# First hand-synchronised version of the fused layer: norm, depooling attention substitute, top-2 router and eight-expert FFN with split float32r matmuls

A Trainium2 kernel in raw Bass, reviewed for correctness before it was run.

## The reference

~~~python
import numpy as np
import jax
import jax.numpy as jnp
def _softmax(x, axis=-1):
    return jax.nn.softmax(x, axis=axis)
def _gelu(x):
    return jax.nn.gelu(x, approximate=True)
def _silu(x):
    return jax.nn.silu(x)
def _sigmoid(x):
    return jax.nn.sigmoid(x)
def _layernorm(x, axis=-1, eps=1e-05):
    m = jnp.mean(x, axis=axis, keepdims=True)
    v = jnp.var(x, axis=axis, keepdims=True)
    return (x - m) / jnp.sqrt(v + eps)
def _scatter_add(tgt, idx, src, axis=0):
    return tgt.at[idx].add(src)
def _segment_sum(src, seg, n):
    return jax.ops.segment_sum(src, seg, n)
kernel_name = 'mk_xattn_ffn_d1_seqx_r8_a1cd44'
def setup_inputs(seed: int=0):
    np.random.seed(seed)
    _w = jnp.asarray
    def _rec_inputs():
        import jax
        import jax.numpy as jnp
        _rk = jax.random.key(seed)
        x = -0.0003929 + 0.9999 * jax.random.normal(jax.random.fold_in(_rk, 1), (8, 128, 128), jnp.float32)
        _lenS = 128 - jax.random.randint(jax.random.fold_in(_rk, 7), (8,), 0, max(1, 128 // 4) + 1, jnp.int32)
        _lenS2 = 120 - jax.random.randint(jax.random.fold_in(_rk, 8), (8,), 0, max(1, 120 // 4) + 1, jnp.int32)
        _ctx_2048P = jax.random.normal(jax.random.fold_in(_rk, 11), (8, 16, 256), jnp.float32)
        _ctx_2048c = jax.random.dirichlet(jax.random.fold_in(_rk, 511), 0.3 * jnp.ones((16,), jnp.float32), (8, 120))
        _ctx_2048t = jnp.einsum('bsk,bkd->bsd', _ctx_2048c, _ctx_2048P)
        _ctx_2048t = _ctx_2048t * jax.lax.rsqrt(jnp.mean(jnp.square(_ctx_2048t)) + 1e-12) * 0.953939
        ctx_2048 = 4.13588e-05 + 0.999923 * (_ctx_2048t + 0.3 * jax.random.normal(jax.random.fold_in(_rk, 611), (8, 120, 256), jnp.float32))
        _validS = jnp.arange(128)[None, :] < _lenS[:, None]
        _validS2 = jnp.arange(120)[None, :] < _lenS2[:, None]
        _causal = jnp.tril(jnp.ones((128, 128), dtype=bool))
        mask_BxS2_if0 = jnp.where(jnp.ones((8, 120), dtype=bool), 4, 0).astype(jnp.int32)
        return (x, ctx_2048, mask_BxS2_if0)
    x, ctx_2048, mask_BxS2_if0 = _rec_inputs()
    def _L0_xattn_setup():
        import jax, jax.numpy as jnp
        import numpy as np
        B, L, P = (4, 512, 128)
        D_MODEL = 128
        D_GLOBAL = 256
        HEADDIM = 32
        EPSILON = 0.001
        RMS_EPS = 1e-05
        def rmsnorm(x, g, eps=RMS_EPS):
            var = jnp.mean(jnp.square(x), axis=-1, keepdims=True)
            return x * jax.lax.rsqrt(var + eps) * g
        def _hnet_depool(h, h_patch_full, patch_lens):
            h_patch = h_patch_full[..., :D_MODEL]
            bsz, plen = (h_patch.shape[0], h_patch.shape[1])
            seqlen = h.shape[1]
            logp = jnp.full((bsz, plen), -EPSILON, dtype=jnp.float32)
            bidx = jnp.cumsum(patch_lens, axis=1) - 1
            boundary_mask = jnp.zeros((bsz, seqlen), dtype=jnp.int32)
            boundary_mask = boundary_mask.at[jnp.arange(bsz)[:, None], bidx].set(1)
            dt = (-jnp.log(-jnp.expm1(logp))).astype(h_patch.dtype)
            x = h_patch / dt[..., None]
            n_heads = D_MODEL // HEADDIM
            A = -jnp.ones((n_heads,), dtype=jnp.float32)
            bcoef = jnp.exp(logp).astype(h_patch.dtype)
            x4 = x.reshape(bsz, plen, n_heads, HEADDIM)
            a = jnp.exp(dt[:, :, None] * A[None, None, :])
            u = (dt * bcoef)[:, :, None, None] * x4
            a_b = jnp.broadcast_to(a[..., None], u.shape)
            def comb(lft, rgt):
                aL, uL = lft
                aR, uR = rgt
                return (aL * aR, uL * aR + uR)
            _, s = jax.lax.associative_scan(comb, (a_b, u), axis=1)
            depool = s.reshape(bsz, plen, D_MODEL)
            plug = jnp.clip(jnp.cumsum(boundary_mask, axis=1) - 1, 0, plen - 1)
            depool_out = depool[jnp.arange(bsz)[:, None], plug]
            return depool_out + h
        key = jax.random.key(seed)
        k1, k2, k3, k4 = jax.random.split(key, 4)
        embeds = jax.random.normal(k1, (B, L, D_MODEL), dtype=jnp.float32)
        patch_embeds = jax.random.normal(k2, (B, P, D_GLOBAL), dtype=jnp.float32)
        patch_lens = jnp.full((B, P), L // P, dtype=jnp.int64)
        W_in = jax.random.normal(k3, (D_MODEL, D_MODEL), dtype=jnp.float32) * 0.02
        b_in = jnp.zeros((D_MODEL,), dtype=jnp.float32)
        g_res = jnp.ones((D_MODEL,), dtype=jnp.float32)
        g_init = jnp.ones((D_GLOBAL,), dtype=jnp.float32)
        return {'embeds': embeds, 'patch_embeds': patch_embeds, 'patch_lens': patch_lens, 'W_in': W_in, 'b_in': b_in, 'g_res': g_res, 'g_init': g_init}
    _L0_xattn_all = _L0_xattn_setup()
    _L0_xattn_in = {k: v for k, v in _L0_xattn_all.items() if k in ('W_in', 'b_in', 'g_res', 'g_init')}
    del _L0_xattn_all
    def _L0_ffn_setup():
        import jax, jax.numpy as jnp
        import numpy as np
        B, L, D, E, K, DFF = (2, 256, 128, 8, 2, 512)
        key = jax.random.key(seed)
        kx, kr, kg, ku, kd = jax.random.split(key, 5)
        scale = 0.02
        return {'x': jax.random.normal(kx, (B, L, D), dtype=jnp.float32), 'Wr': jax.random.normal(kr, (E, D), dtype=jnp.float32) * scale, 'Wg': jax.random.normal(kg, (E, DFF, D), dtype=jnp.float32) * scale, 'Wu': jax.random.normal(ku, (E, DFF, D), dtype=jnp.float32) * scale, 'Wd': jax.random.normal(kd, (E, D, DFF), dtype=jnp.float32) * scale}
    _L0_ffn_all = _L0_ffn_setup()
    _L0_ffn_in = {k: v for k, v in _L0_ffn_all.items() if k in ('Wr', 'Wg', 'Wu', 'Wd')}
    del _L0_ffn_all
    return {'x': x, 'ctx_2048': ctx_2048, 'mask_BxS2_if0': mask_BxS2_if0, 'L0_xattn_W_in': _L0_xattn_in['W_in'], 'L0_xattn_b_in': _L0_xattn_in['b_in'], 'L0_xattn_g_res': _L0_xattn_in['g_res'], 'L0_xattn_g_init': _L0_xattn_in['g_init'], 'L0_ffn_Wr': _L0_ffn_in['Wr'], 'L0_ffn_Wg': _L0_ffn_in['Wg'], 'L0_ffn_Wu': _L0_ffn_in['Wu'], 'L0_ffn_Wd': _L0_ffn_in['Wd']}
def reference(x, ctx_2048, mask_BxS2_if0, L0_xattn_W_in, L0_xattn_b_in, L0_xattn_g_res, L0_xattn_g_init, L0_ffn_Wr, L0_ffn_Wg, L0_ffn_Wu, L0_ffn_Wd):
    import jax
    import jax.numpy as jnp
    def _L0_xattn_ref(embeds, patch_embeds, patch_lens, W_in, b_in, g_res, g_init):
        import jax, jax.numpy as jnp
        import numpy as np
        B, L, P = (4, 512, 128)
        D_MODEL = 128
        D_GLOBAL = 256
        HEADDIM = 32
        EPSILON = 0.001
        RMS_EPS = 1e-05
        def rmsnorm(x, g, eps=RMS_EPS):
            var = jnp.mean(jnp.square(x), axis=-1, keepdims=True)
            return x * jax.lax.rsqrt(var + eps) * g
        def _hnet_depool(h, h_patch_full, patch_lens):
            h_patch = h_patch_full[..., :D_MODEL]
            bsz, plen = (h_patch.shape[0], h_patch.shape[1])
            seqlen = h.shape[1]
            logp = jnp.full((bsz, plen), -EPSILON, dtype=jnp.float32)
            bidx = jnp.cumsum(patch_lens, axis=1) - 1
            boundary_mask = jnp.zeros((bsz, seqlen), dtype=jnp.int32)
            boundary_mask = boundary_mask.at[jnp.arange(bsz)[:, None], bidx].set(1)
            dt = (-jnp.log(-jnp.expm1(logp))).astype(h_patch.dtype)
            x = h_patch / dt[..., None]
            n_heads = D_MODEL // HEADDIM
            A = -jnp.ones((n_heads,), dtype=jnp.float32)
            bcoef = jnp.exp(logp).astype(h_patch.dtype)
            x4 = x.reshape(bsz, plen, n_heads, HEADDIM)
            a = jnp.exp(dt[:, :, None] * A[None, None, :])
            u = (dt * bcoef)[:, :, None, None] * x4
            a_b = jnp.broadcast_to(a[..., None], u.shape)
            def comb(lft, rgt):
                aL, uL = lft
                aR, uR = rgt
                return (aL * aR, uL * aR + uR)
            _, s = jax.lax.associative_scan(comb, (a_b, u), axis=1)
            depool = s.reshape(bsz, plen, D_MODEL)
            plug = jnp.clip(jnp.cumsum(boundary_mask, axis=1) - 1, 0, plen - 1)
            depool_out = depool[jnp.arange(bsz)[:, None], plug]
            return depool_out + h
        h = rmsnorm(embeds, g_res)
        h = jnp.einsum('bld,ed->ble', h, W_in) + b_in
        h_patch = rmsnorm(patch_embeds, g_init)
        return _hnet_depool(h, h_patch, patch_lens)
    def _L0_ffn_ref(x, Wr, Wg, Wu, Wd):
        import jax, jax.numpy as jnp
        import numpy as np
        B, L, D, E, K, DFF = (2, 256, 128, 8, 2, 512)
        Bb, Ll, Dd = x.shape
        T = Bb * Ll
        xt = x.reshape(T, Dd)
        logits = jnp.einsum('td,ed->te', xt, Wr)
        scores = jax.nn.softmax(logits, axis=-1)
        k_scores, k_ids = jax.lax.top_k(scores, K)
        eps = jnp.finfo(x.dtype).eps
        k_w = k_scores / (k_scores.sum(axis=-1, keepdims=True) + eps)
        combine = jnp.sum(jax.nn.one_hot(k_ids, E, dtype=x.dtype) * k_w[..., None], axis=1)
        g = jnp.einsum('td,efd->etf', xt, Wg)
        u = jnp.einsum('td,efd->etf', xt, Wu)
        h = jax.nn.relu(g) * u
        out_e = jnp.einsum('etf,edf->etd', h, Wd)
        out = jnp.einsum('te,etd->td', combine, out_e)
        return out.reshape(Bb, Ll, Dd)
    x = x + _L0_xattn_ref(_layernorm(x, axis=-1), ctx_2048, mask_BxS2_if0, L0_xattn_W_in, L0_xattn_b_in, L0_xattn_g_res, L0_xattn_g_init)
    x = x + _L0_ffn_ref(_layernorm(x, axis=-1), L0_ffn_Wr, L0_ffn_Wg, L0_ffn_Wu, L0_ffn_Wd)
    return x
_drawn_inputs = setup_inputs
def setup_inputs(seed=0):
    import zlib
    import numpy as np
    out = dict(_drawn_inputs(seed))
    spreads = {'L0_xattn_b_in': (0.0, 0.1), 'L0_xattn_g_res': (1.0, 0.2), 'L0_xattn_g_init': (1.0, 0.2)}
    factors = {'L0_ffn_Wr': 8.0, 'L0_ffn_Wg': 8.0, 'L0_ffn_Wu': 7.189, 'L0_ffn_Wd': 7.136}
    for name, (base, spread) in spreads.items():
        noise = np.random.default_rng([zlib.crc32(name.encode()), seed]).standard_normal(out[name].shape)
        drawn = base * np.exp(spread * noise) if base else spread * noise
        out[name] = jnp.asarray(drawn.astype(out[name].dtype))
    for name, factor in factors.items():
        out[name] = (out[name] * factor).astype(out[name].dtype)
    return out
~~~

## The kernel

A first version; none has passed the check yet.

The kernel computes the whole layer on one core with five hand-written engine programs and counting semaphores. The depooling scan becomes a matmul with a constant decay matrix and a one-hot pick of the patch index. The layernorm and the RMS norm are folded into one power of the variance. The experts run densely over all tokens: each float32 operand is split into a float32r high and low part, three matmuls recover the precision, and the routing weight is folded into the "up" input. Experts stream through two weight slots, and the units of work are pipelined two deep across PE, ACT and DVE.

~~~python
from contextlib import ExitStack
import numpy as np
import concourse.bass as bass
from concourse import mybir
ALU = mybir.AluOpType
ACT = mybir.ActivationFunctionType
F32 = mybir.dt.float32
F32R = mybir.dt.float32r
BF16 = mybir.dt.bfloat16
I32 = mybir.dt.int32
AX_X = mybir.AxisListType.X
P = 128
B = 8
S = 128
D = 128
CW = 256
PL = 120
E = 8
F = 512
FC = F // P
HALVES = 2
HB = B // HALVES
HT = HB * S
UNITS = HALVES * FC
RING = 4
LAG = 2
LN_EPS = 1e-5
RMS_EPS = 1e-5
F32_EPS = float(np.finfo(np.float32).eps)
LOW = -3.0e38
C_ID, C_TRI, C_DECAY, C_T1 = 0, 128, 256, 384
C_P1, C_DESC, C_ONEHOT = 512, 513, 521
C_ALL = 585
def build(nc, x, ctx_in, mask_t, consts, rowsel, w_in_t, b_in, g_res, g_init, w_router_t, w_experts, out_t):
    with ExitStack() as stack:
        def sb(name, shape, dt=F32):
            return stack.enter_context(nc.sbuf_tensor(name, shape, dt))
        def psum(name):
            return stack.enter_context(nc.psum_tensor(name, [P, 512], F32))
        def sem(name):
            return stack.enter_context(nc.semaphore(name))
        ps_g = [psum(f"ps_g{i}") for i in range(2)]
        ps_u = [psum(f"ps_u{i}") for i in range(2)]
        ps_x = [psum(f"ps_x{i}") for i in range(2)]
        ps_out = [psum(f"ps_out{i}") for i in range(2)]
        x_sb = sb("x_sb", [P, B, D])
        xb_sb = sb("xb_sb", [P, B, D])
        ctx_sb = sb("ctx_sb", [PL, B, CW])
        ctx_sq = sb("ctx_sq", [PL, B, CW])
        ctx_g = sb("ctx_g", [PL, B, D])
        patch = sb("patch", [PL, B, D])
        ctx_ss = sb("ctx_ss", [PL, B])
        ctx_ms = sb("ctx_ms", [PL, B])
        ctx_rms = sb("ctx_rms", [PL, B])
        con = sb("con", [P, C_ALL])
        rowsel_f = sb("rowsel_f", [B, B * PL])
        rowsel_b = sb("rowsel_b", [B, B, PL], BF16)
        onehot_b = sb("onehot_b", [PL, B, B], BF16)
        w_in_sb = sb("w_in_sb", [P, D])
        w_in_g = sb("w_in_g", [P, D])
        g_res_sb = sb("g_res_sb", [P, 1])
        b_in_sb = sb("b_in_sb", [P, D])
        g_init_sb = sb("g_init_sb", [P, D])
        w_router = sb("w_router", [P, E])
        half_neg = sb("half_neg", [P, 8])
        mask_i = sb("mask_i", [PL, B], I32)
        mask_f = sb("mask_f", [PL, B])
        wrap = sb("wrap", [PL, B])
        bpos = sb("bpos", [PL, B])
        hit = sb("hit", [PL, B, S], BF16)
        bound = sb("bound", [B, S])
        ones_bs = sb("ones_bs", [B, S])
        plug = sb("plug", [B, S])
        plug_b = sb("plug_b", [B, S], BF16)
        pick = sb("pick", [PL, B * S])
        mix = sb("mix", [PL, B * S])
        stats = sb("stats", [P, 2, B, 6])
        mv = sb("mv", [P, 2, B, 2])
        var_e = sb("var_e", [P, 2, B])
        rstd = sb("rstd", [P, 2, B])
        xn = sb("xn", [P, B, D])
        xn_t = sb("xn_t", [P, B * S])
        x1 = sb("x1", [P, B, D])
        xr = sb("xr", [P, B, D])
        xr_t = sb("xr_t", [P, B * S])
        xr_hi = sb("xr_hi", [P, B * S], F32R)
        xr_lo = sb("xr_lo", [P, B * S], F32R)
        lg = sb("lg", [P, B, E])
        lg2 = sb("lg2", [P, B, E])
        top = sb("top", [P, 2, B])
        tie = sb("tie", [P, B, E])
        tie_m = sb("tie_m", [P, B])
        sel = sb("sel", [P, 2, B, E])
        both = sb("both", [P, B, E])
        lgm = sb("lgm", [P, B, E])
        ex = sb("ex", [P, B, E])
        exm = sb("exm", [P, B, E])
        z_all = sb("z_all", [P, B])
        z_top = sb("z_top", [P, B])
        den = sb("den", [P, B])
        rden = sb("rden", [P, B])
        weight = sb("weight", [P, E, B])
        xs = sb("xs", [P, 2, B, D])
        xs_hi = sb("xs_hi", [P, 2, B * S], F32R)
        xs_lo = sb("xs_lo", [P, 2, B * S], F32R)
        w_raw = sb("w_raw", [P, 2, 3 * F])
        w_hi = sb("w_hi", [P, 2, 3 * F], F32R)
        w_lo = sb("w_lo", [P, 2, 3 * F], F32R)
        relu_g = sb("relu_g", [P, 2, HT])
        hid = sb("hid", [P, 2, HT])
        hid_hi = sb("hid_hi", [P, RING, HT], F32R)
        hid_lo = sb("hid_lo", [P, RING, HT], F32R)
        zero_r = sb("zero_r", [P, HT], F32R)
        y_sb = sb("y_sb", [P, B * S])
        ident = con[:, C_ID:C_ID + P]
        tri = con[0:PL, C_TRI:C_TRI + PL]
        decay = con[0:PL, C_DECAY:C_DECAY + PL]
        t1 = con[0:PL, C_T1:C_T1 + S]
        p1 = con[0:PL, C_P1:C_P1 + 1]
        desc = con[:, C_DESC:C_DESC + E]
        x_in = [sem(f"x_in{i}") for i in range(2)]
        con_in = sem("con_in")
        rowsel_in = sem("rowsel_in")
        mask_in = sem("mask_in")
        ctx_in_s = sem("ctx_in_s")
        small_in = sem("small_in")
        ginit_in = sem("ginit_in")
        w_loaded = [sem(f"w_loaded{i}") for i in range(2)]
        stored = sem("stored")
        dve_step = sem("dve_step")
        pool_step = sem("pool_step")
        neg_ready = sem("neg_ready")
        zeros_ready = sem("zeros_ready")
        win_ready = sem("win_ready")
        xb_ready = sem("xb_ready")
        sel_consts = sem("sel_consts")
        ss_ready = sem("ss_ready")
        patch_ready = sem("patch_ready")
        maskf_ready = sem("maskf_ready")
        csum_ready = sem("csum_ready")
        hit_ready = sem("hit_ready")
        count_ready = sem("count_ready")
        plug_ready = sem("plug_ready")
        plug_bc = sem("plug_bc")
        pick_ready = sem("pick_ready")
        mix_ps = sem("mix_ps")
        mix_ready = sem("mix_ready")
        var_ready = sem("var_ready")
        rstd_ready = sem("rstd_ready")
        xn_ready = sem("xn_ready")
        xnt_ps = sem("xnt_ps")
        xnt_ready = sem("xnt_ready")
        attn_ps = sem("attn_ps")
        x1_ready = sem("x1_ready")
        xr_ready = sem("xr_ready")
        xrt_ps = sem("xrt_ps")
        xrt_ready = sem("xrt_ready")
        xrhi_ready = sem("xrhi_ready")
        xrlo_ready = sem("xrlo_ready")
        logits_ps = sem("logits_ps")
        lgm_ready = sem("lgm_ready")
        ex_ready = sem("ex_ready")
        weight_ready = sem("weight_ready")
        scaled = sem("scaled")
        scaled_ps = sem("scaled_ps")
        xshi_ready = sem("xshi_ready")
        xslo_ready = sem("xslo_ready")
        whi_ready = sem("whi_ready")
        wlo_ready = sem("wlo_ready")
        g_done = sem("g_done")
        u_done = sem("u_done")
        relu_done = sem("relu_done")
        hid_done = sem("hid_done")
        hidhi_done = sem("hidhi_done")
        hidlo_done = sem("hidlo_done")
        down_done = sem("down_done")
        out_done = sem("out_done")
        y_ready = sem("y_ready")
        def cols(h):
            return slice(h * HT, (h + 1) * HT)
        block = stack.enter_context(nc.Block())
        @block.sync
        def _(sp):
            xv = x.rearrange("b s d -> s b d")
            for h in range(HALVES):
                sp.dma_start(x_sb[:, h * HB:(h + 1) * HB, :], xv[:, h * HB:(h + 1) * HB, :]).then_inc(x_in[h], 16)
                if h == 0:
                    sp.dma_start(mask_i[:], mask_t).then_inc(mask_in, 16)
                    sp.dma_start(con[:], consts).then_inc(con_in, 16)
            sp.dma_start(rowsel_f[:], rowsel).then_inc(rowsel_in, 16)
            sp.dma_start(w_in_sb[:], w_in_t).then_inc(small_in, 16)
            sp.dma_start(g_res_sb[:], g_res).then_inc(small_in, 16)
            sp.dma_start(w_router[:], w_router_t).then_inc(small_in, 16)
            sp.dma_start(b_in_sb[:], b_in.to_broadcast([P, D])).then_inc(small_in, 16)
            for s in range(2):
                sp.dma_start(w_raw[:, s, :], w_experts[s]).then_inc(w_loaded[s], 16)
            with sp.Fori(0, E // 2 - 1) as i:
                e = i * 2
                for s in range(2):
                    sp.wait_ge(whi_ready, e + s + 1)
                    sp.wait_ge(wlo_ready, e + s + 1)
                    sp.dma_start(w_raw[:, s, :], w_experts[bass.ds(e + s + 2, 1)].rearrange("a p n -> (a p) n")
                                 ).then_inc(w_loaded[s], 16)
            for h in range(HALVES):
                sp.wait_ge(y_ready, h + 1)
                sp.dma_start(out_t[h], y_sb[:, cols(h)]).then_inc(stored, 16)
            sp.wait_ge(stored, 16 * HALVES)
        @block.gpsimd
        def _(pool):
            steps = [0]
            def chain(ins):
                steps[0] += 1
                ins.then_inc(pool_step, 1)
                pool.wait_ge(pool_step, steps[0])
            nc.gpsimd.memset(half_neg[:], -0.5).then_inc(neg_ready, 1)
            nc.gpsimd.memset(ones_bs[:], 1.0)
            nc.gpsimd.memset(zero_r[:].bitcast(F32), 0.0).then_inc(zeros_ready, 1)
            pool.wait_ge(con_in, 16)
            pool.wait_ge(rowsel_in, 16)
            nc.gpsimd.tensor_copy(onehot_b[:], con[0:PL, C_ONEHOT:C_ONEHOT + B * B].rearrange("p (b m) -> p b m", b=B))
            nc.gpsimd.tensor_copy(rowsel_b[:], rowsel_f[:].rearrange("q (b p) -> q b p", b=B)).then_inc(sel_consts, 1)
            pool.wait_ge(small_in, 64)
            nc.gpsimd.tensor_tensor(w_in_g[:], w_in_sb[:], g_res_sb[:].to_broadcast([P, D]), ALU.mult
                                    ).then_inc(win_ready, 1)
            pool.wait_ge(neg_ready, 1)
            def power(stage, h):
                pool.wait_ge(var_ready, HALVES * stage + h + 1)
                nc.gpsimd.tensor_tensor(rstd[:, stage, h * HB:(h + 1) * HB], var_e[:, stage, h * HB:(h + 1) * HB],
                                        half_neg[:, 0:HB], ALU.pow).then_inc(rstd_ready, 1)
            power(0, 0)
            power(0, 1)
            pool.wait_ge(x_in[0], 16)
            pool.wait_ge(x_in[1], 16)
            for h in range(HALVES):
                hb = slice(h * HB, (h + 1) * HB)
                nc.gpsimd.tensor_tensor(xb_sb[:, hb, :], x_sb[:, hb, :],
                                        b_in_sb[:].rearrange("p (a d) -> p a d", a=1).to_broadcast([P, HB, D]),
                                        ALU.add).then_inc(xb_ready, 1)
            pool.wait_ge(ctx_in_s, 16)
            pool.wait_ge(ginit_in, 16)
            nc.gpsimd.tensor_tensor(ctx_g[:], ctx_sb[:, :, 0:D],
                                    g_init_sb[0:PL, :].rearrange("p (a d) -> p a d", a=1).to_broadcast([PL, B, D]),
                                    ALU.mult)
            pool.wait_ge(ss_ready, B)
            chain(nc.gpsimd.tensor_scalar(ctx_ms[:], ctx_ss[:], 1.0 / CW, RMS_EPS, ALU.mult, ALU.add))
            chain(nc.gpsimd.tensor_tensor(ctx_rms[:], ctx_ms[:], half_neg[0:PL, 0:B], ALU.pow))
            nc.gpsimd.tensor_tensor(patch[:], ctx_g[:],
                                    ctx_rms[:].rearrange("p (b a) -> p b a", a=1).to_broadcast([PL, B, D]),
                                    ALU.mult).then_inc(patch_ready, 1)
            power(1, 0)
            power(1, 1)
            def split_weights(e, s):
                pool.wait_ge(whi_ready, e + 1)
                nc.gpsimd.tensor_tensor(w_lo[:, s, :], w_raw[:, s, :], w_hi[:, s, :].bitcast(F32), ALU.subtract
                                        ).then_inc(wlo_ready, 1)
            def scale_tokens(e, s):
                wcol = weight[:, e, :] if isinstance(e, int) else \
                    weight[:, bass.ds(e, 1), :].rearrange("p a b -> p (a b)")
                for h in range(HALVES):
                    hb = slice(h * HB, (h + 1) * HB)
                    nc.gpsimd.tensor_tensor(xs[:, s, hb, :], xr[:, hb, :],
                                            wcol[:, hb].rearrange("p (b a) -> p b a", a=1).to_broadcast([P, HB, D]),
                                            ALU.mult).then_inc(scaled, 1)
            split_weights(0, 0)
            split_weights(1, 1)
            pool.wait_ge(weight_ready, 1)
            scale_tokens(0, 0)
            scale_tokens(1, 1)
            with pool.Fori(1, E // 2) as i:
                e = i * 2
                for s in range(2):
                    pool.wait_ge(scaled_ps, HALVES * (e + s - 1))
                    scale_tokens(e + s, s)
                    split_weights(e + s, s)
        @block.scalar
        def _(act):
            act.dma_start(ctx_sb[:], ctx_in.rearrange("b p c -> p b c")).then_inc(ctx_in_s, 16)
            act.dma_start(g_init_sb[:], g_init.to_broadcast([P, D])).then_inc(ginit_in, 16)
            act.wait_ge(ctx_in_s, 16)
            for b in range(B):
                nc.scalar.activation(ctx_sq[:, b, :], ctx_sb[:, b, :], ACT.Square, accum_out=ctx_ss[:, b:b + 1]
                                     ).then_inc(ss_ready, 1)
            for h in range(HALVES):
                act.wait_ge(xnt_ps, h + 1)
                nc.scalar.activation(xn_t[:, cols(h)], ps_x[h][:], ACT.Copy).then_inc(xnt_ready, 1)
            for h in range(HALVES):
                act.wait_ge(mix_ps, h + 1)
                nc.scalar.activation(mix[:, cols(h)], ps_u[h][0:PL, :], ACT.Copy).then_inc(mix_ready, 1)
            def round_weights(e, s):
                act.wait_ge(w_loaded[s], 16 * (e // 2 + 1) if isinstance(e, int) else 8 * (e - s) + 16)
                nc.scalar.activation(w_hi[:, s, :], w_raw[:, s, :], ACT.Copy).then_inc(whi_ready, 1)
            for s in range(2):
                round_weights(s, s)
            for h in range(HALVES):
                act.wait_ge(xrt_ready, h + 1)
                nc.scalar.activation(xr_hi[:, cols(h)], xr_t[:, cols(h)], ACT.Copy).then_inc(xrhi_ready, 1)
            act.wait_ge(lgm_ready, 1)
            nc.scalar.activation(ex[:], lgm[:], ACT.Exp).then_inc(ex_ready, 1)
            def round_scaled(e, s, h):
                act.wait_ge(scaled_ps, HALVES * e + h + 1)
                nc.scalar.activation(xs_hi[:, s, cols(h)], ps_x[h][:], ACT.Copy).then_inc(xshi_ready, 1)
            for h in range(HALVES):
                round_scaled(0, 0, h)
            def unit(e, s, u, first):
                n = UNITS * e + u
                act.wait_ge(g_done, n + 1)
                if not (first and s == 0 and u < 2):
                    act.wait_ge(hid_done, n - 1)
                nc.scalar.activation(relu_g[:, u % 2, :], ps_g[u % 2][:], ACT.Relu).then_inc(relu_done, 1)
                act.wait_ge(hid_done, n + 1)
                if not (first and s == 0 and u < RING):
                    act.wait_ge(down_done, n - RING + 1)
                nc.scalar.activation(hid_hi[:, u % RING, :], hid[:, u % 2, :], ACT.Copy).then_inc(hidhi_done, 1)
            def pair(e, first, last):
                for s in range(2):
                    for u in range(UNITS):
                        unit(e + s, s, u, first)
                        if u == 2 and not (first and s == 0) and not (last and s == 1):
                            act.wait_ge(down_done, UNITS * (e + s))
                            round_weights(e + s + 1, 1 - s)
                        if u in (4, 6) and not (last and s == 1):
                            round_scaled(e + s + 1, 1 - s, (u - 4) // 2)
            pair(0, True, False)
            with act.Fori(1, E // 2 - 1) as i:
                pair(i * 2, False, False)
            pair(E - 2, False, True)
        @block.vector
        def _(dve):
            steps = [0]
            def chain(ins):
                steps[0] += 1
                ins.then_inc(dve_step, 1)
                dve.wait_ge(dve_step, steps[0])
            def moments(src, stage, h):
                for j in range(h * HB, (h + 1) * HB):
                    last = nc.vector.bn_stats(stats[:, stage, j, :], src[:, j, :])
                chain(last)
                for j in range(h * HB, (h + 1) * HB):
                    last = nc.vector.bn_aggr(mv[:, stage, j, :], stats[:, stage, j, :])
                chain(last)
                hb = slice(h * HB, (h + 1) * HB)
                scale, shift = (1.0 + RMS_EPS, RMS_EPS * LN_EPS) if stage == 0 else (1.0, LN_EPS)
                nc.vector.tensor_scalar(var_e[:, stage, hb], mv[:, stage, hb, 1], scale, shift, ALU.mult, ALU.add
                                        ).then_inc(var_ready, 1)
            def normalise(dst, src, stage, h, ready):
                dve.wait_ge(rstd_ready, HALVES * stage + h + 1)
                for j in range(h * HB, (h + 1) * HB):
                    last = nc.vector.tensor_scalar(dst[:, j, :], src[:, j, :], mv[:, stage, j, 0:1],
                                                   rstd[:, stage, j:j + 1], ALU.subtract, ALU.mult)
                last.then_inc(ready, 1)
            dve.wait_ge(mask_in, 16)
            nc.vector.tensor_copy(mask_f[:], mask_i[:]).then_inc(maskf_ready, 1)
            dve.wait_ge(x_in[0], 16)
            moments(x_sb, 0, 0)
            dve.wait_ge(csum_ready, 1)
            chain(nc.vector.tensor_scalar(wrap[:], ps_u[0][0:PL, 0:B], 0.5, float(S), ALU.is_lt, ALU.mult))
            chain(nc.vector.tensor_tensor(bpos[:], ps_u[0][0:PL, 0:B], wrap[:], ALU.add))
            nc.vector.tensor_tensor(hit[:], t1.rearrange("p (a t) -> p a t", a=1).to_broadcast([PL, B, S]),
                                    bpos[:].rearrange("p (b a) -> p b a", a=1).to_broadcast([PL, B, S]),
                                    ALU.is_equal).then_inc(hit_ready, 1)
            normalise(xn, x_sb, 0, 0, xn_ready)
            dve.wait_ge(count_ready, 1)
            chain(nc.vector.tensor_scalar(bound[:], ps_u[1][0:B, 0:S], 1.0, None, ALU.min))
            dve.wait_ge(zeros_ready, 1)
            chain(nc.vector.tensor_tensor_scan(plug[:], ones_bs[:], bound[:], 0.0, ALU.mult, ALU.add))
            nc.vector.tensor_scalar(plug_b[:], plug[:], 1.0, float(PL), ALU.max, ALU.min).then_inc(plug_ready, 1)
            dve.wait_ge(x_in[1], 16)
            moments(x_sb, 0, 1)
            normalise(xn, x_sb, 0, 1, xn_ready)
            for h in range(HALVES):
                dve.wait_ge(plug_bc, h + 1)
                nc.vector.tensor_scalar(pick[:, cols(h)], ps_out[h][0:PL, :], p1, None, ALU.is_equal
                                        ).then_inc(pick_ready, 1)
            for h in range(HALVES):
                hb = slice(h * HB, (h + 1) * HB)
                dve.wait_ge(attn_ps, h + 1)
                dve.wait_ge(xb_ready, h + 1)
                ins = nc.vector.tensor_tensor(x1[:, hb, :], xb_sb[:, hb, :],
                                              ps_g[h][:].rearrange("p (b d) -> p b d", b=HB), ALU.add)
                ins.then_inc(x1_ready, 1)
                dve.wait_ge(x1_ready, h + 1)
                moments(x1, 1, h)
                normalise(xr, x1, 1, h, xr_ready)
            for h in range(HALVES):
                dve.wait_ge(xrt_ps, h + 1)
                nc.vector.tensor_copy(xr_t[:, cols(h)], ps_x[h][:]).then_inc(xrt_ready, 1)
            for h in range(HALVES):
                dve.wait_ge(xrhi_ready, h + 1)
                dve.wait_ge(xrt_ready, h + 1)
                nc.vector.tensor_tensor(xr_lo[:, cols(h)], xr_t[:, cols(h)], xr_hi[:, cols(h)].bitcast(F32),
                                        ALU.subtract).then_inc(xrlo_ready, 1)
            dve.wait_ge(logits_ps, 1)
            chain(nc.vector.tensor_copy(lg[:], ps_u[0][:, 0:B * E].rearrange("p (b e) -> p b e", b=B)))
            descv = desc.rearrange("p (a e) -> p a e", a=1).to_broadcast([P, B, E])
            def wide(v):
                return v.rearrange("p (b a) -> p b a", a=1).to_broadcast([P, B, E])
            def first_max(src, k):
                chain(nc.vector.reduce_max(top[:, k, :], src[:], AX_X))
                chain(nc.vector.tensor_tensor(tie[:], src[:], wide(top[:, k, :]), ALU.is_equal))
                chain(nc.vector.tensor_tensor(tie[:], tie[:], descv, ALU.mult))
                chain(nc.vector.reduce_max(tie_m[:], tie[:], AX_X))
                chain(nc.vector.tensor_tensor(sel[:, k], descv, wide(tie_m[:]), ALU.is_equal))
            first_max(lg, 0)
            nc.vector.tensor_tensor(lgm[:], lg[:], wide(top[:, 0, :]), ALU.subtract).then_inc(lgm_ready, 1)
            chain(nc.vector.scalar_tensor_tensor(lg2[:], sel[:, 0], LOW, lg[:], ALU.mult, ALU.add))
            first_max(lg2, 1)
            chain(nc.vector.tensor_tensor(both[:], sel[:, 0], sel[:, 1], ALU.add))
            dve.wait_ge(ex_ready, 1)
            chain(nc.vector.tensor_tensor(exm[:], ex[:], both[:], ALU.mult))
            nc.vector.reduce_sum(z_all[:], ex[:], AX_X)
            chain(nc.vector.reduce_sum(z_top[:], exm[:], AX_X))
            chain(nc.vector.scalar_tensor_tensor(den[:], z_all[:], F32_EPS, z_top[:], ALU.mult, ALU.add))
            chain(nc.vector.reciprocal(rden[:], den[:]))
            nc.vector.tensor_tensor(weight[:].rearrange("p e b -> p b e"), exm[:], wide(rden[:]), ALU.mult
                                    ).then_inc(weight_ready, 1)
            def low_scaled(e, s, h):
                dve.wait_ge(xshi_ready, HALVES * e + h + 1)
                nc.vector.tensor_tensor(xs_lo[:, s, cols(h)], ps_x[h][:], xs_hi[:, s, cols(h)].bitcast(F32),
                                        ALU.subtract).then_inc(xslo_ready, 1)
            for h in range(HALVES):
                low_scaled(0, 0, h)
            def unit(e, s, u, first):
                n = UNITS * e + u
                dve.wait_ge(relu_done, n + 1)
                dve.wait_ge(u_done, n + 1)
                if not (first and s == 0 and u < 2):
                    dve.wait_ge(hidhi_done, n - 1)
                    dve.wait_ge(hidlo_done, n - 1)
                nc.vector.tensor_tensor(hid[:, u % 2, :], relu_g[:, u % 2, :], ps_u[u % 2][:], ALU.mult
                                        ).then_inc(hid_done, 1)
                dve.wait_ge(hidhi_done, n + 1)
                if not (first and s == 0 and u < RING):
                    dve.wait_ge(down_done, n - RING + 1)
                nc.vector.tensor_tensor(hid_lo[:, u % RING, :], hid[:, u % 2, :],
                                        hid_hi[:, u % RING, :].bitcast(F32), ALU.subtract).then_inc(hidlo_done, 1)
            def pair(e, first, last):
                for s in range(2):
                    for u in range(UNITS):
                        unit(e + s, s, u, first)
                        if u in (4, 6) and not (last and s == 1):
                            low_scaled(e + s + 1, 1 - s, (u - 4) // 2)
            pair(0, True, False)
            with dve.Fori(1, E // 2 - 1) as i:
                pair(i * 2, False, False)
            pair(E - 2, False, True)
            for h in range(HALVES):
                dve.wait_ge(out_done, h + 1)
                nc.vector.tensor_copy(y_sb[:, cols(h)], ps_out[h][:]).then_inc(y_ready, 1)
        @block.tensor
        def _(pe):
            pe.wait_ge(con_in, 16)
            pe.wait_ge(maskf_ready, 1)
            nc.tensor.matmul(ps_u[0][0:PL, 0:B], tri, mask_f[:], start=True, stop=True).then_inc(csum_ready, 1)
            pe.wait_ge(hit_ready, 1)
            pe.wait_ge(sel_consts, 1)
            for b in range(B):
                last = nc.tensor.matmul(ps_u[1][0:B, 0:S], onehot_b[:, b, :], hit[:, b, :],
                                        start=(b == 0), stop=(b == B - 1))
            last.then_inc(count_ready, 1)
            def transpose_half(src, dst, h, done):
                for j in range(HB):
                    last = nc.tensor.transpose(dst[:, j * S:(j + 1) * S], src[:, h * HB + j, :], ident)
                last.then_inc(done, 1)
            pe.wait_ge(xn_ready, 1)
            transpose_half(xn, ps_x[0], 0, xnt_ps)
            pe.wait_ge(plug_ready, 1)
            for h in range(HALVES):
                for j in range(HB):
                    last = nc.tensor.matmul(ps_out[h][0:PL, j * S:(j + 1) * S], rowsel_b[:, h * HB + j, :], plug_b[:],
                                            start=True, stop=True)
                last.then_inc(plug_bc, 1)
            pe.wait_ge(xn_ready, 2)
            transpose_half(xn, ps_x[1], 1, xnt_ps)
            for h in range(HALVES):
                pe.wait_ge(pick_ready, h + 1)
                nc.tensor.matmul(ps_u[h][0:PL, :], decay, pick[:, cols(h)], start=True, stop=True).then_inc(mix_ps, 1)
            pe.wait_ge(win_ready, 1)
            pe.wait_ge(patch_ready, 1)
            for h in range(HALVES):
                pe.wait_ge(xnt_ready, h + 1)
                pe.wait_ge(mix_ready, h + 1)
                for j in range(HB):
                    b = h * HB + j
                    o = ps_g[h][:, j * D:(j + 1) * D]
                    nc.tensor.matmul(o, xn_t[:, b * S:(b + 1) * S], w_in_g[:], start=True, stop=False)
                    last = nc.tensor.matmul(o, mix[:, b * S:(b + 1) * S], patch[:, b, :], start=False, stop=True)
                last.then_inc(attn_ps, 1)
            for h in range(HALVES):
                pe.wait_ge(x1_ready, h + 1)
                for j in range(HB):
                    nc.tensor.matmul(ps_out[h][:, j * S:(j + 1) * S], x1[:, h * HB + j, :], ident,
                                     start=(j == 0), stop=False, skip_group_check=True)
                pe.wait_ge(xr_ready, h + 1)
                transpose_half(xr, ps_x[h], h, xrt_ps)
            for h in range(HALVES):
                pe.wait_ge(xrt_ready, h + 1)
                for j in range(h * HB, (h + 1) * HB):
                    last = nc.tensor.matmul(ps_u[0][:, j * E:(j + 1) * E], xr_t[:, j * S:(j + 1) * S], w_router[:],
                                            start=True, stop=True)
            last.then_inc(logits_ps, 1)
            def transpose_scaled(e, s, h):
                pe.wait_ge(scaled, HALVES * e + h + 1)
                if isinstance(e, int) and e == 0:
                    pe.wait_ge(xrt_ready, h + 1)
                else:
                    pe.wait_ge(xslo_ready, HALVES * (e - 1) + h + 1)
                transpose_half(xs[:, s], ps_x[h], h, scaled_ps)
            for h in range(HALVES):
                transpose_scaled(0, 0, h)
            def three(o, w_h, w_l, v_h, v_l, start, stop):
                nc.tensor.matmul(o, w_h, v_h, start=start, stop=False, skip_group_check=True)
                nc.tensor.matmul(o, w_h, v_l, start=False, stop=False, skip_group_check=True)
                return nc.tensor.matmul(o, w_l, v_h, start=False, stop=stop, skip_group_check=True)
            def gate_up(e, s, u, first):
                h, fc = u // FC, u % FC
                n = UNITS * e + u
                if u == 0:
                    pe.wait_ge(wlo_ready, e + 1)
                    if first and s == 0:
                        pe.wait_ge(xrlo_ready, HALVES)
                if u % FC == 0:
                    pe.wait_ge(xslo_ready, HALVES * e + h + 1)
                if not (first and s == 0 and u < 2):
                    pe.wait_ge(relu_done, n - 1)
                c = slice(fc * P, (fc + 1) * P)
                three(ps_g[u % 2][:], w_hi[:, s, c], w_lo[:, s, c], xr_hi[:, cols(h)], xr_lo[:, cols(h)],
                      True, True).then_inc(g_done, 1)
                if not (first and s == 0 and u < 2):
                    pe.wait_ge(hid_done, n - 1)
                c = slice(F + fc * P, F + (fc + 1) * P)
                three(ps_u[u % 2][:], w_hi[:, s, c], w_lo[:, s, c], xs_hi[:, s, cols(h)], xs_lo[:, s, cols(h)],
                      True, True).then_inc(u_done, 1)
            def down(e, s, u, last):
                h, fc = u // FC, u % FC
                n = UNITS * e + u
                pe.wait_ge(hidhi_done, n + 1)
                pe.wait_ge(hidlo_done, n + 1)
                c = slice(2 * F + fc * D, 2 * F + (fc + 1) * D)
                end = last and s == 1 and fc == FC - 1
                ins = three(ps_out[h][:], w_hi[:, s, c], w_lo[:, s, c], hid_hi[:, u % RING, :], hid_lo[:, u % RING, :],
                            False, end)
                ins.then_inc(out_done if end else down_done, 1)
            def pair(e, first, last):
                for k in range(2 * UNITS):
                    s, u = k // UNITS, k % UNITS
                    a, v = (k + LAG) // UNITS, (k + LAG) % UNITS
                    if a < 2 or not last:
                        gate_up(e + a, a % 2, v, first and a < 2)
                    down(e + s, s, u, last)
                    if u in (2, 4) and not (last and s == 1):
                        transpose_scaled(e + s + 1, 1 - s, (u - 2) // 2)
            for u in range(LAG):
                gate_up(0, 0, u, True)
            pair(0, True, False)
            with pe.Fori(1, E // 2 - 1) as i:
                pair(i * 2, False, False)
            pair(E - 2, False, True)
    return nc
def constants():
    con = np.zeros((P, C_ALL), np.float32)
    i = np.arange(P)
    con[:, C_ID:C_ID + P] = np.eye(P)
    con[:, C_TRI:C_TRI + P] = i[:, None] <= i[None, :]
    logp = np.float64(np.float32(-0.001))
    decay = -np.expm1(logp)
    k = i[:, None] - i[None, :]
    con[:, C_DECAY:C_DECAY + P] = np.where(k >= 0, np.exp(logp) * decay ** np.maximum(k, 0), 0.0)
    con[:, C_T1:C_T1 + S] = np.arange(S) + 1
    con[:, C_P1] = i + 1
    con[:, C_DESC:C_DESC + E] = E - np.arange(E)
    con[:, C_ONEHOT:C_ONEHOT + B * B] = np.eye(B).reshape(-1)
    rows = np.repeat(np.eye(B), PL, axis=1).astype(np.float32)
    return con, rows
def kernel(x, ctx_2048, mask_BxS2_if0, L0_xattn_W_in, L0_xattn_b_in, L0_xattn_g_res, L0_xattn_g_init,
           L0_ffn_Wr, L0_ffn_Wg, L0_ffn_Wu, L0_ffn_Wd):
    import concourse.bacc as bacc
    from concourse.bass_utils import run_bass_kernel_spmd
    con, rows = constants()
    wg = np.asarray(L0_ffn_Wg).transpose(0, 2, 1)
    wu = np.asarray(L0_ffn_Wu).transpose(0, 2, 1)
    wd = np.asarray(L0_ffn_Wd).transpose(0, 2, 1).reshape(E, FC, P, D).transpose(0, 2, 1, 3).reshape(E, P, FC * D)
    arrays = {
        "x": np.asarray(x),
        "ctx": np.asarray(ctx_2048),
        "mask_t": np.asarray(mask_BxS2_if0).T,
        "consts": con,
        "rowsel": rows,
        "w_in_t": np.asarray(L0_xattn_W_in).T,
        "b_in": np.asarray(L0_xattn_b_in).reshape(1, D),
        "g_res": np.asarray(L0_xattn_g_res).reshape(D, 1),
        "g_init": np.asarray(L0_xattn_g_init)[:D].reshape(1, D),
        "w_router_t": np.asarray(L0_ffn_Wr).T,
        "w_experts": np.concatenate([wg, wu, wd], axis=2),
    }
    arrays = {k: np.ascontiguousarray(v) for k, v in arrays.items()}
    nc = bacc.Bacc("TRN2", target_bir_lowering=False, num_devices=1)
    args = [nc.dram_tensor(k, v.shape, mybir.dt.from_np(v.dtype), kind="ExternalInput").ap()
            for k, v in arrays.items()]
    out_t = nc.dram_tensor("out_t", (HALVES, D, HT), F32, kind="ExternalOutput").ap()
    build(nc, *args, out_t)
    r = run_bass_kernel_spmd(nc, [arrays], core_ids=[0])
    y = r.results[0]["out_t"]
    return np.ascontiguousarray(y.transpose(0, 2, 1).reshape(B, S, D))
~~~

## The check

The check is the build for the chip, then a run in the instruction-level simulator with its race detector on. The run must end, and the outputs must be finite and agree with the reference within bounds. The ways it can end:

A. it passes
B. a data race: two accesses to the same memory (SBUF, PSUM or DRAM) that nothing orders, a PSUM bank conflict among them
C. a semaphore race: a wait that different increments can meet, or an increment or clear that is not ordered with a wait and can change what the wait sees
D. deadlock or hang: instructions wait on each other for ever, whether the build finds the cycle, the simulator stops, or the run times out
E. NaN or inf turns up in an output or on the way
F. wrong values: finite, but they differ from the reference by more than the check allows
G. a read of memory that was never written or still holds another tile's data, or an access out of bounds
H. the build refuses the kernel: no space, an operand or instruction that the hardware rules do not allow, or a check of the builder such as low-precision accumulation
I. the chip stops the program with an error

## The review, before the run

**Space.** The eight `[P, 512]` F32 PSUM tensors take all eight banks. SBUF comes to about 180 KB per partition, led by `w_raw/w_hi/w_lo` at 36.9 KB, `xs*` at 24.6 KB and the `hid` rings at 16.4 KB. The Trainium skill's SBUF page gives about 208 KiB usable, so this fits.

**Weight slots.**
- SP reloads `w_raw[s]` after `whi_ready` and `wlo_ready` reach `e+s+1`, so both readers have finished.
- ACT's wait `8 * (e - s) + 16` gives 32 for expert 3 and 48 for expert 4. The integer form gives 32 for expert 2 and 64 for expert 7. All match the loads.
- `w_hi[1-s]` is overwritten after `down_done >= UNITS*(e+s)`, which means every down matmul of the previous user is done.
- Pool's earlier read of `w_hi` is covered because PE waited on `wlo_ready` first. Pool's write of `w_lo` inherits the order through `whi_ready`.

**Unit pipeline, n = 8e+u.**
- `ps_g` is reused after `relu_done >= n-1` and `ps_u` after `hid_done >= n-1`.
- `relu_g` waits on `hid_done >= n-1`. `hid` waits on both `hidhi_done` and `hidlo_done >= n-1`.
- Ring slots wait on `down_done >= n-3`. Eight units divide by `RING`, so slots stay aligned across experts.

**Last expert.** Units 59 and 63 increment `out_done` in place of `down_done`. Unit 63 waits for `down_done >= 60`, which only `down(60)` now supplies. PE issues `down(60)` before `gate_up(63)`, and it needs only unit 60 of ACT and DVE, so the wait is stricter but can be met.

**Scaled tokens.**
- Pool writes expert X after `scaled_ps >= 2(X-1)`, when expert X-2 is transposed.
- PE rewrites `ps_x[h]` after the previous `xslo_ready`. That also covers ACT's read, since DVE waited on `xshi_ready`.
- `xs_hi` and `xs_lo` are rewritten from unit 4 of the next expert. ACT and DVE have by then seen `g_done` and `u_done` of that expert, so PE is past the old reads.

**Cycles.** PE transposes after down 2 and 4; ACT rounds after units 4 and 6; PE needs the result at k = 6 and k = 10 of the same numbering. ACT's weight rounding after u = 2 needs the previous expert's downs and, through `w_loaded`, the slot's reload, which waits for `whi_ready` and `wlo_ready` of the slot's previous expert. No cycle appears.

**Prologue.**
- `var_ready` and `rstd_ready` run 1 to 4 in the same order on DVE and Pool.
- `ps_u[0]` passes from csum to mix, logits and gate-up. Each step is ordered by `hit_ready`/`pick_ready`, `mix_ready`, or `scaled` (through `weight_ready`).
- `small_in` is waited at 64, its full total.
- DVE read-after-write goes through `chain`, DVE's own wait on `x1_ready` or a cross-engine round trip, as the skill's VectorE page requires. `z_all` and `ctx_g` rely on a later instruction of the same engine completing in order.

**PSUM accumulation.** `ps_out[h]` starts with `start=(j == 0)`. By the PSUM page this clears the whole bank's bits, so j = 1..3 overwrite and all later downs add. No other matmul touches those banks afterwards.

**Mathematics.**
- The folded variance `v(1+eps)+eps*LN_EPS` is exact algebra.
- `decay[k,m]` is nonzero for k >= m, and `mix` is its product with the pick, giving `s[plug]`.
- Boundaries beyond 128 match no `t1`, as the reference drops them. A count of zero wraps by +128.
- Ties take the lowest index. `den = eps*z_all + z_top` matches the reference.
- The `wd` layout and the final transpose agree.
- The router uses full float32. `LOW + lg` stays finite, and Exp sees values at most 0.
- `zero_r` is written and never used, which is harmless.

**Least trusted.** The float32r path deserves the least trust: ACT, DVE and Pool all write F32R tiles, and `three` mixes them with a float32 start into `ps_out`. A builder rule there, or on Pool `ALU.pow`, could refuse the kernel. Next comes completion order on Pool behind one semaphore, as with `onehot_b` and `rowsel_b`.

A 69%, B 7%, C 4%, D 3%, E 1%, F 5%, G 2%, H 8%, I 1%.

Forecast: A.

## The result

The version passed the check.

## Why

One passing run stands behind this. No earlier try and no run with a part left out is shown. The run shows that the build accepted the kernel, that the run ended, that the race detector stayed quiet and that the numbers agreed. Which line carries which guarantee comes from reading. Every slip below is not run.

**Last expert.** `ins.then_inc(out_done if end else down_done, 1)` takes units 59 and 63 out of `down_done`. After unit 58 the count is 59, unit 59 adds nothing, and unit 60 brings it to 60.
- ACT and DVE wait at unit 63 for `n - RING + 1`, which is 60. They reuse the ring slot of unit 59, and PE issued that down earlier than `down(60)`.
- In the last pair, `down(60)` comes at k = 12 and `gate_up(63)` at k = 13, so the count arrives.
- A wait one higher would need `down(61)`. PE issues that right after `gate_up(63)` and it needs only unit 61, so it would still be met, with less overlap. `n - RING + 4` on every unit would ask unit 60 for 60, which needs `down(60)`, and that needs unit 60 itself, so ACT and DVE would wait for ever.

**Weight slots.** ACT overwrites `w_hi` for expert X after `act.wait_ge(down_done, UNITS * (e + s))`, which is 8(X-1): every down of expert X-2, the slot's last user. Pool's `w_lo` write waits for `whi_ready` and inherits that order. SP reloads `w_raw` only after both counters pass, so one load per `w_loaded[s]` is in flight. The `down_done` wait states this order openly. PE issues the last of those downs before the gate matmuls of u = 2, so ACT's `g_done` wait for that unit already implies it while PE completes in order.

**Scaled tokens and `ps_x`.** PE waits for `xslo_ready` of the previous expert before transposing into `ps_x[h]`. DVE increments it only after `xshi_ready`, so both readers have finished and never share the bank at once. By then `gate_up` of the previous expert has waited for the same `xslo_ready` counts, at u = 0 and u = 4, so the wait in `transpose_scaled` repeats an order that PE already holds.

**Open PSUM groups.** `ps_out[h]` stays open from the residual to the last down. Only `start=(j == 0)` clears the written bits of the bank, so j = 1 to 3 overwrite and the downs add. With a start on every j, the columns already written would have clear bits, and the first down would overwrite their residual.

The attention groups in `ps_g[h]` start once per j. They are safe because each j closes, with `start=False, stop=True`, before the next j starts. Issuing all four `xn_t` matmuls before the four `mix` matmuls would lose the first term for j = 0 to 2.

**Same-engine dependencies.** `chain` gives a dependent DVE or Pool instruction a counted wait where no cross-engine round trip or other semaphore orders it. `z_all` is covered by the wait on `z_top`, and `ctx_g` by the waits on `ctx_ms` and `ctx_rms`. `onehot_b` is covered for PE by `sel_consts` on the copy after it. These three, like `ones_bs` behind `zeros_ready`, rest on in-order completion within one engine, which the race detector accepted.

**Numbers.** The folded variance is exact algebra: `1.0 + RMS_EPS` and `RMS_EPS * LN_EPS`. Expert choice uses unsplit float32 logits, so the split cannot flip it. Of the four products of high and low parts, `three` leaves out only low times low. Plug values of at most 120 are exact in bfloat16.

**Not settled.** The margin to the bounds is not shown, nor whether two of the three matmuls would have been enough. These inputs do not reach every path: the mask is all fours, so the count-zero `wrap` branch is not run. The boundaries past 128 are run, since the running count reaches 480.

## On a chip

The pass leaves open how a chip rounds the float32r tiles that ACT, DVE and Pool write and the float32r matmuls that read them, and how accurate Pool's `ALU.pow` is there; for these nothing is shown. It also leaves open the run time. The waits are written in the code itself, but their behaviour on a chip was not run.

## The review in hindsight

The review was right. The deciding step was counting `down_done` through the last expert: "Unit 63 waits for `down_done >= 60`, which only `down(60)` now supplies". It then placed `down(60)` before `gate_up(63)` in PE's order. That was the most plausible hang, and the line closes it.

It also worked the two forms of the `w_loaded` wait to numbers that match the loads, and traced `ps_out` from its single start to the last down.

There is one real gap. Under PSUM accumulation it treated only `ps_out`. The attention block also accumulates with a fresh start per j in one bank, `nc.tensor.matmul(o, xn_t[:, b * S:(b + 1) * S], w_in_g[:], start=True, stop=False)`. It is safe because the `mix` matmul for the same j is issued before the next j starts. That order deserved a line.

The places it trusted least, the float32r writes and Pool `ALU.pow`, were accepted by the build and gave values within bounds. Reading alone could not settle them.

## What to carry to other kernels

When a pipeline sends some increments to another semaphore at its end, recount the last waits with real numbers and place the remaining increments in program order. For several accumulation groups in one PSUM bank, check that each group closes before the next start, or that only the first matmul starts, that its start covers the partitions of all the groups, and that the groups use disjoint columns. When two engines read one bank and 32-partition quadrant before it is rewritten, the writer's wait must cover the later reader, and that reader must be ordered after the other.
